# A change to a kernel

A Trainium2 kernel in Tile for eight cores. Each change is traced through the code before it is run; then its result is given, and at the end why.

## The inputs

From the reference program:

~~~python
kernel_name = 'mk_audio_tower_d1_tok_aud1d512_c5a754'
~~~

The reference program's inputs, by name, type and shape, before any split over the cores:

~~~text
x: bfloat16 [64, 80000]
L0_attn_Wk: bfloat16 [512, 32]
L0_attn_bk: bfloat16 [32]
L0_attn_Wq: bfloat16 [512, 32]
L0_attn_bq: bfloat16 [32]
L0_attn_Wv: bfloat16 [512, 512]
L0_attn_bv: bfloat16 [512]
L0_attn_set_weights: bfloat16 [4]
L0_attn_pos_freqs: bfloat16 [8]
L0_attn_Wg: bfloat16 [512, 512]
L0_attn_bg: bfloat16 [512]
L0_attn_pos_weight: bfloat16 [1]
L0_attn_Wo: bfloat16 [512, 512]
L0_attn_bo: bfloat16 [512]
L0_ffn_Wg: bfloat16 [512, 16]
L0_ffn_bg: bfloat16 [16]
L0_ffn_We: bfloat16 [16, 512, 512]
L0_ffn_be: bfloat16 [16, 512]
~~~

## The kernel

This version passes the check below. Lines that stand in the diff are not repeated here, as marked.

~~~python
import numpy as np
import ml_dtypes
import concourse.bass as bass
from concourse import mybir
from concourse.libnrt import PhysicalAddress, logical_to_physical_core_id, get_dma_mask_from_physical
BF = mybir.dt.bfloat16
F32 = mybir.dt.float32
U32 = mybir.dt.uint32
ACT = mybir.ActivationFunctionType
ALU = mybir.AluOpType
ENG = mybir.EngineType
PI = 3.1415925
NTOK = 157
PADT = 160
EPS = 1e-5
def input_shard_spec():
    return {"x": (("core_a", "core_b", "hbm"), None)}
def _consts():
    n = 512
    k = np.arange(n)[:, None].astype(np.float64)
    t = np.arange(n)[None, :].astype(np.float64)
    D = np.cos(np.pi * (2.0 * t + 1.0) * k / (2.0 * n))
    s = np.full((n, 1), np.sqrt(2.0 / n))
    s[0, 0] = np.sqrt(1.0 / n)
    D = (s * D).astype(np.float32).astype(np.float64)
    dbar = D.mean(0)
    Dc = D - dbar[None, :]
    bf = ml_dtypes.bfloat16
    c = {}
    c["dt"] = np.stack([D[0::2, :256].T, D[1::2, :256].T]).astype(np.float32).astype(bf)
    M = np.concatenate([0.5 * (Dc[:, :256] + Dc[:, 511:255:-1]), 0.5 * (Dc[:, :256] - Dc[:, 511:255:-1])], 1)
    c["dc"] = np.ascontiguousarray(M.reshape(4, 128, 4, 8, 16).transpose(3, 1, 0, 2, 4).reshape(8, 128, 256)).astype(np.float32).astype(bf)
    tp = np.arange(128)[:, None]
    tt = np.arange(PADT)[None, :]
    main = (tp <= tt).astype(np.float32)
    p = np.arange(128)
    bd = np.zeros((128, 4, 32), np.float32)
    for q in range(128):
        bd[q, q // 32, q % 32:] = 1.0
    valid = np.zeros((128, 4), np.float32)
    for q in range(128):
        if q % 32 < NTOK - 128:
            valid[q, q // 32] = 1.0
    c["cb"] = np.concatenate([np.eye(128), main, bd.reshape(128, 128), valid, np.ones((128, 1)), np.zeros((128, 3))], 1).astype(np.float32).astype(bf)
    f = np.zeros((128, 16 + 320 + 16), np.float32)
    cosrow = (p % 64) < 32
    f[:, 0] = np.where(cosrow, -1.0, 1.0)
    f[:, 1] = np.where(cosrow, -PI / 2, 0.0)
    f[:, 2] = np.where((p % 16) < 8, 0.25, 0.0)
    sidx = (p % 32) // 8
    for q in range(128):
        f[q, 3 + sidx[q]] = 1.0
        f[q, 7 + q // 32] = 1.0
    f[:, 11] = -0.5
    f[:, 12] = 0.5
    f[:, 16:176] = np.arange(PADT)[None, :]
    f[:, 176:336] = 1.0 / np.sqrt((np.arange(PADT)[None, :] + 1.0) * 8.0)
    f[:, 336:352] = np.arange(16)[None, :]
    c["cf"] = f
    c["dbar"] = dbar.astype(np.float32)[None, :].astype(bf)
    return c
def kernel(tc, ins, outs):
    nc = tc.nc
    out = outs[0]
    x = ins["x"]
    P = {k[3:]: v for k, v in ins.items() if k.startswith("L0_")}
    C = {k: nc.inline_tensor(v, name="c_" + k) for k, v in _consts().items()}
    V, S, G, T = nc.vector, nc.scalar, nc.gpsimd, nc.tensor
    We = P["ffn_We"]
# ... lines 70 to 76 stand in the diff
            return psp.tile([128, 512], F32, name=name, tag="P", bufs=5)
        def pst():
# ... lines 79 to 85 stand in the diff
            e.dma_start(out=xg[g][:, 0:4, :], in_=x[4 * g:4 * g + 4, 0:65536].rearrange("b (p f) -> p b f", f=512))
            for j in range(4):
                e2.dma_start(out=xg[g][32 * j:32 * j + 28, 4, :],
                             in_=x[4 * g + j, 65536:156 * 512].rearrange("(p f) -> p f", f=512))
            e2.dma_start(out=xg[g][28:128:32, 4, 0:128], in_=x[4 * g:4 * g + 4, 156 * 512:80000])
        cb = cst.tile([128, 424], BF, name="cb")
        cf = cst.tile([128, 352], F32, name="cf")
# ... lines 93 to 111 stand in the diff
        nc.sync.dma_start(out=dt[:], in_=C["dt"].rearrange("e (c p) k -> p (e c) k", p=128))
        def bcast(name, vec, n):
            t = cst.tile([128, n], BF, name=name)
            G.dma_start(out=t[:], in_=vec[None, :].to_broadcast([128, n]))
            return t
        bcol = cst.tile([128, 4], BF, name="bcol")
        for i, b in enumerate(("bk", "bk", "bq", "bq")):
            G.dma_start(out=bcol[32 * i:32 * i + 32, 0:1], in_=P["attn_" + b][:, None])
        bgc = cst.tile([128, 4], BF, name="bgc")
        with nc.allow_non_contiguous_dma(reason="small bias"):
            G.dma_start(out=bgc[:], in_=P["attn_bg"].rearrange("(c p) -> p c", p=128))
        fr = cst.tile([128, 1], BF, name="fr")
        for o in (64, 72):
            G.dma_start(out=fr[o:o + 8, :], in_=P["attn_pos_freqs"][:, None])
        bv = bcast("bv", P["attn_bv"], 512)
        bo = bcast("bo", P["attn_bo"], 512)
        sw = bcast("sw", P["attn_set_weights"], 4)
        pw = bcast("pw", P["attn_pos_weight"], 1)
# ... lines 130 to 146 stand in the diff
            dn = wrk.tile(shape, F32, name=nm + "dn")
# ... lines 148 to 175 stand in the diff
        fkq = fkv[:, :, 0:128]
        fv = fkv[:, :, 128:640]
        fg = fgt[:, :, :]
        def fw():
            pk_ = ps("pfk")
            for k in range(4):
                T.matmul(pk_[0:64, 0:64], lhsT=dc[:, k, :], rhs=wkq[:, k, :], start=(k == 0), stop=(k == 3))
            V.tensor_copy(fsl[:, 0:128].rearrange("p (a b n) -> p a b n", a=2, b=2),
                          pk_[0:64, 0:64].rearrange("p (a n) -> p a n", a=2)[:, :, None, :].to_broadcast([64, 2, 2, 32]))
            for n, w in ((128, wv), (640, wg)):
                pp = ps("pf")
# ... lines 187 to 192 stand in the diff
                    cc.remote_dma_broadcast_einops(dst[:], src, remote_sem=cc.sems[n], repeat="R (c p) f -> S (R p) c f", sizes={"c": 4})
                for n, (dst, src) in enumerate(parts):
                    cc.wait_inc(cc.sems[n], 16, acquire=[dst[:]])
        def late_loads():
            V.tensor_copy(wo[0:1, 0, 0:1], fkv[0:1, 0, 0:1])
            nc.sync.dma_start(out=wo[:], in_=wr(P["attn_Wo"]))
        kT = [cst.tile([128, 4, 160], BF, name=f"kT{g}") for g in range(2)]
        qT = [cst.tile([128, 4, 160], BF, name=f"qT{g}") for g in range(2)]
        amat = [cst.tile([128, 5, 160], BF, name=f"amat{g}") for g in range(2)]
        atl = [cst.tile([128, 2, 4, 32], BF, name=f"atl{g}") for g in range(2)]
        def prep():
            frf = cst.tile([128, 1], F32, name="frf")
            V.tensor_copy(frf[64:80, :], fr[64:80, :])
            pf = cst.tile([128, 160], F32, name="pf")
            pr = cst.tile([128, 160], F32, name="pr")
            h = slice(64, 80)
            V.tensor_scalar(pf[h, :], cf[h, 16:176], frf[h, :], cf[h, 2:3], ALU.mult, ALU.add)
            V.tensor_scalar(pr[h, :], pf[h, :], 12582912.0, None, ALU.add)
            V.tensor_scalar(pr[h, :], pr[h, :], 12582912.0, None, ALU.subtract)
            V.tensor_tensor(pf[h, :], pf[h, :], pr[h, :], ALU.subtract)
            pk = cst.tile([128, 160], BF, name="pk")
            S.activation(pk[h, :], pf[h, :], ACT.Sin, scale=2 * PI)
            pq = cst.tile([128, 160], BF, name="pq")
            V.scalar_tensor_tensor(pq[h, :], pk[h, :], cs[h, :], cf[h, 176:336], ALU.mult, ALU.mult)
            pqn = cst.tile([128, 160], BF, name="pqn")
            V.scalar_tensor_tensor(pqn[h, :], pk[h, :], csh[h, :], cf[h, 176:336], ALU.mult, ALU.mult)
            for g in range(2):
                V.tensor_copy(kT[g][h, :, :], pk[h, None, :].to_broadcast([16, 4, 160]))
                V.tensor_copy(qT[g][h, :, :], pqn[h, None, :].to_broadcast([16, 4, 160]))
            pa = ps("pa")
            T.matmul(pa[:, 0:160], lhsT=pk[h, 0:128], rhs=pq[h, :], start=True, stop=True)
            pb = ps("pb")
            pkt = cst.tile([128, 4, 32], BF, name="pkt")
            V.tensor_copy(pkt[h, :, :], pk[h, None, 128:160].to_broadcast([16, 4, 32]))
            T.matmul(pb[:, 0:128], lhsT=pkt[h, :, :].rearrange("p a b -> p (a b)"),
                     rhs=pq[h, None, 128:160].to_broadcast([16, 4, 32]), start=True, stop=True)
            for g in range(2):
                G.tensor_copy(amat[1][:, 4, :], amat[0][:, 4, :]) if g else V.tensor_tensor(amat[g][:, 4, :], pa[:, 0:160], maskm, ALU.mult)
                G.tensor_copy(atl[1][:, 1, :, :], atl[0][:, 1, :, :]) if g else V.tensor_tensor(atl[g][:, 1, :, :].rearrange("p a b -> p (a b)"), pb[:, 0:128], maskbd, ALU.mult)
# ... lines 232 to 238 stand in the diff
        kTt = two([128, 4, 32], "kTt")
        idx = two([128, 4, 8], "idx", U32)
        gate = two([128, 4], "gate", F32)
        gatet = two([128, 2], "gatet", F32)
        r1, s1, nm1, ssq1, mu1 = (two([128, 5], n, F32) for n in ("r1", "s1", "nm1", "ssq1", "mu1"))
        r2, ssq2, sm2, mu2 = (two([128, 6], n, F32) for n in ("r2", "ssq2", "sm2", "mu2"))
# ... lines 245 to 257 stand in the diff
            V.tensor_tensor(var, mu, mu, ALU.mult)
            V.scalar_tensor_tensor(var, ssq, 1.0 / 512, var, ALU.mult, ALU.subtract)
            V.tensor_scalar(var, var, EPS, None, ALU.add)
# ... lines 261 to 293 stand in the diff
            for c in range(4):
                T.matmul(o, lhsT=fkq[:, c, :], rhs=xT[g][:, c, 2 * u:2 * u + 2, :], start=(c == 0), stop=(c == 3))
            t = wrk.tile([128, 320], F32, name="tkq")
            S.activation(t[:], o, ACT.Tanh, bias=bkq[:])
            V.scalar_tensor_tensor(t[:], t[:], cf[:, 0:1], t[:], ALU.mult, ALU.max)
            S.activation(kT[g][0:64, 2 * u:2 * u + 2, :], t[0:64, :].rearrange("p (b t) -> p b t", b=2), ACT.Sin,
                         scale=PI, bias=cf[0:64, 1:2])
            q = wrk.tile([128, 2, 160], BF, name="qraw")
            S.activation(q[64:128, :, :], t[64:128, :].rearrange("p (b t) -> p b t", b=2), ACT.Sin,
                         scale=PI, bias=cf[64:128, 1:2])
            V.tensor_tensor(qT[g][0:64, 2 * u:2 * u + 2, :], q[64:128, :, :],
                            wn[64:128, None, :].to_broadcast([64, 2, 160]), ALU.mult)
        def vval(g, i):
            if vv[g] is None:
                alloc(vv, g, "vv")
            pp = ps("pv")
            for c in range(4):
                T.matmul(pp[:], lhsT=tok(xT[g], xTt[g], c, i), rhs=fv[:, c, :], start=(c == 0), stop=(c == 3))
            V.tensor_tensor(vv[g][:, i, :], pp[:], bv[:], ALU.add)
        def gt(g, u, d):
            if th[g] is None:
                alloc(th, g, "th", (128, 4, 4, 160))
            pp = ps("pg")
            for c in range(4):
                T.matmul(pp[:, 0:320], lhsT=fg[:, c, 128 * d:128 * d + 128], rhs=xT[g][:, c, 2 * u:2 * u + 2, :],
                         start=(c == 0), stop=(c == 3))
            S.activation(th[g][:, d, 2 * u:2 * u + 2, :], pp[:, 0:320].rearrange("p (b t) -> p b t", b=2), ACT.Tanh,
                         scale=0.5, bias=bg2[:, d:d + 1])
        def am(g, u):
            pp = ps("pA")
            for b in range(2):
                T.matmul(pp[:, 160 * b:160 * b + 160], lhsT=kT[g][0:80, 2 * u + b, 0:128], rhs=qT[g][0:80, 2 * u + b, :],
                         start=(b == 0), stop=(b == 1), skip_group_check=True)
            V.tensor_tensor(amat[g][:, 2 * u:2 * u + 2, :], pp[:, 0:320].rearrange("p (b t) -> p b t", b=2),
                            maskm[:, None, :].to_broadcast([128, 2, 160]), ALU.mult)
        def amt(g):
            pp = ps("pAt")
            G.tensor_copy(kTt[g][0:80, :, :], kT[g][0:80, :, 128:160])
            T.matmul(pp[:, 0:128], lhsT=kTt[g][0:80, :, :].rearrange("p a b -> p (a b)"), rhs=qT[g][0:80, :, 128:160], start=True, stop=True)
            V.tensor_tensor(atl[g][:, 0, :, :].rearrange("p a b -> p (a b)"), pp[:, 0:128], maskbd, ALU.mult)
        def hs(g, i):
            if base[g] is None:
                alloc(base, g, "base")
            pp = ps("ph")
            for e in range(2):
# ... lines 339 to 348 stand in the diff
            pp = pst2()
            dsl = slice(128 * d, 128 * d + 128)
            for b in range(2):
                j = 2 * u + b
                T.matmul(pp[:, b, 0:320], lhsT=vv[g][:, j, dsl], rhs=amat[g][:, j:5:4 - j, :], start=True, stop=False,
                         skip_group_check=True)
                T.matmul(pp[:, b, 0:320].rearrange("p (s t) -> p s t", s=2)[:, :, 128:160],
                         lhsT=vv[g][:, 4, dsl], rhs=atl[g][:, :, j, :], start=False, stop=True, skip_group_check=True)
            tm = wrk.tile([128, 2, 160], F32, name="tm")
            V.scalar_tensor_tensor(tm[:], th[g][:, d, 2 * u:2 * u + 2, :], 1.0, pp[:, :, 0:160], ALU.add, ALU.mult)
            V.tensor_tensor(tg[g][:, d, 2 * u:2 * u + 2, :], tm[:], pp[:, :, 160:320], ALU.add)
            G.tensor_copy(tgt[g][:, d, 64 * u:64 * u + 64].rearrange("p (j t) -> p j t", j=2), tg[g][:, d, 2 * u:2 * u + 2, 128:160])
        def rows(g, u):
            return slice(0, 128) if g == 0 else slice(64 * u, 64 * u + 64)
        def wout(g, i, u=0):
            if h1[g] is None:
                alloc(h1, g, "h1")
            pp = ps("po")
            if i < 4:
                q = slice(0, 128)
                k = (1, 2, 4, 5)[i]
                for d in range(4):
                    T.matmul(pp[:], lhsT=tg[g][:, d, i, 0:128], rhs=wo[:, d, :], start=(d == 0), stop=(d == 3))
            else:
                q = rows(g, u)
                k = 3 * u
                for d in range(4):
                    T.matmul(pp[q, :], lhsT=tgt[g][:, d, q], rhs=wo[:, d, :], start=(d == 0), stop=(d == 3),
                             tile_position=(0, q.start))
            V.scalar_tensor_tensor(h1[g][q, i, :], pp[q, :], 1.0, base[g][q, i, :], ALU.mult, ALU.add, accum_out=sm2[g][q, k:k + 1])
            j1 = wrk.tile([128, 512], BF, name="junka", bufs=1)
            S.activation(j1[q, :], h1[g][q, i, :], ACT.Square, accum_out=ssq2[g][q, k:k + 1])
        def stats2(g, u):
            sl = slice(3 * u, 3 * u + 3)
            V.tensor_scalar(mu2[g][:, sl], sm2[g][:, sl], 1.0 / 512, None, ALU.mult)
            var = wrk.tile([128, 6], F32, name="var2")
            rstd(var[:, sl], ssq2[g][:, sl], mu2[g][:, sl], r2[g][:, sl], 3)
        def t2(g, i, u=0):
            if xn[g] is None:
                alloc(xn, g, "xn")
                alloc(xnT, g, "xnT", (128, 5, 4, 128))
            q, k = (slice(0, 128), (1, 2, 4, 5)[i]) if i < 4 else (rows(g, u), 3 * u)
            V.tensor_scalar(xn[g][q, i, :], h1[g][q, i, :], mu2[g][q, k:k + 1], r2[g][q, k:k + 1], ALU.subtract, ALU.mult)
            pt = pst()
            for c in range(4):
                T.transpose(pt[:, c, q], xn[g][q, i, 128 * c:128 * c + 128], ident[q, q])
            S.copy(xnT[g][:, i, :, q], pt[:, :, q])
        def logits(g, u):
            pm = ps("pm")
            j0 = 2 * u
            q = rows(g, u)
            for c in range(4):
                csl = slice(128 * c, 128 * c + 128)
                T.matmul(pm[:, 2 * c:2 * c + 2], lhsT=xn[g][q, 4, csl], rhs=validt[q, j0:j0 + 2], start=(c == 0), stop=False,
                         skip_group_check=True)
            for j in range(2):
                for c in range(4):
                    csl = slice(128 * c, 128 * c + 128)
                    T.matmul(pm[:, 2 * c + j:2 * c + j + 1], lhsT=xn[g][:, j0 + j, csl], rhs=ones, start=False,
                             stop=(j == 1 and c == 3), skip_group_check=True)
            mh = wrk.tile([128, 8], BF, name="mh")
            ml = wrk.tile([128, 8], BF, name="ml")
            V.tensor_copy(mh[:], pm[:, 0:8])
            V.tensor_tensor(ml[:], pm[:, 0:8], mh[:], ALU.subtract)
            pl = ps("pl")
            n = 0
            for j in range(2):
                for m in (mh, ml):
                    for c in range(4):
                        T.matmul(pl[:, 16 * j:16 * j + 16], lhsT=m[:, 2 * c + j:2 * c + j + 1].to_broadcast([128, 128]),
                                 rhs=fwg[:, c, :], start=(n == 0), stop=(n == 15), skip_group_check=True)
                        n += 1
            lg = wrk.tile([128, 2, 16], F32, name="lg")
            V.scalar_tensor_tensor(lg[:], pl[:, 0:32].rearrange("p (a b) -> p a b", a=2), 1.0 / NTOK,
                                   fbg[:, None, :].to_broadcast([128, 2, 16]), ALU.mult, ALU.add)
            mx = wrk.tile([128, 2, 8], F32, name="mx")
            for j in range(2):
                V.max(mx[:, j, :], lg[:, j, :])
                V.max_index(idx[g][:, j0 + j, :], mx[:, j, :], lg[:, j, :])
# ... lines 428 to 437 stand in the diff
            gs = gate[g][:, j0:j0 + 2]
            V.reduce_sum(gs, ex[:], axis=mybir.AxisListType.X)
            V.reciprocal(gs, gs)
            js = slice(0, 4) if g == 0 else slice(j0, j0 + 2)
            if g or u:
                gj = wrk.tile([128, 4], F32, name="gj")
                V.tensor_tensor(gj[:, js], gate[g][:, js], cf[:, 7 + js.start:7 + js.stop], ALU.mult)
                V.reduce_sum(gatet[g][:, u:u + 1], gj[:, js], axis=mybir.AxisListType.X)
        def ff(g, j):
            if ot[g] is None:
                alloc(ot, g, "ot")
# ... lines 449 to 455 stand in the diff
            p = rows(g, u)
            pp = ps("pyt")
            for c in range(5):
                for j in js:
                    q = slice(32 * j, 32 * j + 32)
                    if c < 4:
# ... lines 462 to 473 stand in the diff
                rootp = logical_to_physical_core_id(root, arm.node_id_4, trn_type="TRN2")
                pa_ = PhysicalAddress.from_phys(rootp, node_id=arm.node_id_4)
                m = get_dma_mask_from_physical(arm.pa.phys, rootp)
# ... lines 477 to 490 stand in the diff
                            nc.sync.dma_start(out=ov[4 * g + i, 0:128, 0, :], in_=ot[g][:, i, :])
# ... lines 492 to 504 stand in the diff
            for k, l in enumerate(lists):
                for n, f in enumerate(l):
# ... lines 507 to 524 stand in the diff
        inter([(vval, 0, i) for i in ORD], [(am, 0, 0), (am, 0, 1), (amt, 0)])
        inter([(gt, 0, u, d) for u in range(2) for d in W4])
        inter([(av, 0, u, d) for u in range(2) for d in W4],
              [(kq, 1, u) for u in range(2)] + [(gt, 1, u, d) for u in range(2) for d in W4])
        wout(0, 4)
        wout(0, 0)
        wout(0, 1)
        stats2(0, 0)
        wout(0, 2)
        wout(0, 3)
# ... lines 535 to 575 stand in the diff
~~~

## The check

Each version is built for the chip and then run in the instruction-level simulator with its race detector on. The run must end, and the outputs must be finite and agree with the reference within bounds. A version can fail by a data race, a semaphore race, a deadlock, NaN or inf, wrong values, a read of memory that it has not written, or a refusal by the build. The simulator fills memory that was never written with NaN and refuses most reads of bytes that still belong to an earlier tile. Tile gives a tile its slot at its first write; tiles of one tag take their slots in the order in which the code first writes them, while other ready work may be reordered; a deadlock over slots is found when the kernel is built.

## Change 1, to the kernel above

~~~diff
--- before.py
+++ after.py
@@ -70,7 +70,6 @@
     with tc.sbuf_pool(name="cst", bufs=1) as cst, \
          tc.sbuf_pool(name="wrk", bufs=2) as wrk, \
          tc.sbuf_pool(name="wep", bufs=6) as wep, \
-         tc.tile_pool(name="dram", bufs=1, space=bass.MemoryType.DRAM) as dpool, \
          tc.psum_pool(name="ps", bufs=1) as psp:
         S.preload_act_table_set("silu_and_others")
         def ps(name="ps"):
@@ -79,7 +78,7 @@
             return psp.tile([128, 4, 128], BF, name="pst", tag="A", bufs=1)
         def pst2():
             return psp.tile([128, 2, 512], F32, name="pst2", tag="T", bufs=1)
-        xg = [cst.tile([128, 5, 512], BF, name=f"xg{g}", tag="g5", bufs=18) for g in range(2)]
+        xg = [cst.tile([128, 5, 512], BF, name=f"xg{g}", tag="L", bufs=8) for g in range(2)]
         for g in range(2):
             V.memset(xg[g][:, 4, :], 0.0)
         def load_x(g, e, e2):
@@ -93,19 +92,19 @@
         dbar = cst.tile([128, 512], BF, name="dbarb")
         dc = cst.tile([128, 4, 64], BF, name="dcs")
         dt = cst.tile([128, 4, 256], BF, name="dts")
-        wv = cst.tile([128, 4, 512], BF, name="wv", tag="g5", bufs=18)
-        wg = cst.tile([128, 4, 512], BF, name="wg", tag="g5", bufs=18)
+        wv = cst.tile([128, 4, 512], BF, name="wv", tag="L", bufs=8)
+        wg = cst.tile([128, 4, 512], BF, name="wg", tag="L", bufs=8)
         wo = cst.tile([128, 4, 512], BF, name="wo")
         wkq = cst.tile([128, 4, 64], BF, name="wkq")
         wr = lambda w: w.rearrange("(c p) d -> p c d", p=128)
+        S.dma_start(out=dbar[:], in_=C["dbar"][0:1, :].to_broadcast([128, 512]))
         load_x(0, nc.sync, S)
-        S.dma_start(out=dbar[:], in_=C["dbar"][0:1, :].to_broadcast([128, 512]))
+        nc.sync.dma_start(out=wv[:], in_=wr(P["attn_Wv"]))
+        nc.sync.dma_start(out=wg[:], in_=wr(P["attn_Wg"]))
         pid = nc.sync.partition_id()
         nc.sync.dma_start(out=dc[:].rearrange("p k m -> p (k m)"), in_=C["dc"][bass.ds(pid, 1), :, :].rearrange("e p m -> p (e m)"))
         nc.sync.dma_start(out=wkq[:, :, 0:32], in_=wr(P["attn_Wk"]))
         nc.sync.dma_start(out=wkq[:, :, 32:64], in_=wr(P["attn_Wq"]))
-        nc.sync.dma_start(out=wv[:], in_=wr(P["attn_Wv"]))
-        nc.sync.dma_start(out=wg[:], in_=wr(P["attn_Wg"]))
         nc.sync.dma_start(out=cf[:], in_=C["cf"][:, :])
         nc.sync.dma_start(out=cb[:], in_=C["cb"][:, :])
         load_x(1, nc.sync, nc.sync)
@@ -130,17 +129,13 @@
         fbg = bcast("fbg", P["ffn_bg"], 16)
         fwg = cst.tile([128, 4, 16], BF, name="fwg")
         nc.sync.dma_start(out=fwg[:], in_=wr(P["ffn_Wg"]))
+        bea = cst.tile([16, 512], BF, name="bea")
+        nc.sync.dma_start(out=bea[:], in_=P["ffn_be"][:, :])
         ident = cb[:, 0:128]
         maskm = cb[:, 128:288]
         maskbd = cb[:, 288:416]
         validt = cb[:, 416:420]
         ones = cb[:, 420:421]
-        bkq = cst.tile([128, 1], F32, name="bkq")
-        V.tensor_copy(bkq[:], bcol[:, 0:1])
-        onesr = cst.tile([1, 128], BF, name="onesr")
-        V.memset(onesr[:], 1.0)
-        bg2 = cst.tile([128, 4], F32, name="bg2")
-        V.tensor_scalar(bg2[:], bgc[:], 0.5, None, ALU.mult)
         def exp_neg(dst, z, shape, nm):
             th = wrk.tile(shape, F32, name=nm + "th")
             S.activation(th[:], z, ACT.Tanh, scale=0.5)
@@ -148,28 +143,33 @@
             V.tensor_scalar(dn[:], th[:], -1.0, 1.0, ALU.mult, ALU.add)
             V.reciprocal(dn[:], dn[:])
             V.scalar_tensor_tensor(dst, th[:], 1.0, dn[:], ALU.add, ALU.mult)
+        bkq = cst.tile([128, 1], F32, name="bkq")
+        bg2 = cst.tile([128, 4], F32, name="bg2")
         swf = cst.tile([128, 4], F32, name="swf")
-        V.tensor_copy(swf[:], sw[:])
         swm = cst.tile([128, 1], F32, name="swm")
-        V.reduce_max(swm[:], swf[:], axis=mybir.AxisListType.X)
-        V.tensor_scalar(swf[:], swf[:], swm[:], None, ALU.subtract)
         swe = cst.tile([128, 4], F32, name="swe")
-        exp_neg(swe[:], swf[:], [128, 4], "sw")
         sws = cst.tile([128, 1], F32, name="sws")
-        V.reduce_sum(sws[:], swe[:], axis=mybir.AxisListType.X)
-        V.reciprocal(sws[:], sws[:])
         wsel = cst.tile([128, 1], F32, name="wsel")
         wsj = cst.tile([128, 4], F32, name="wsj")
-        V.tensor_tensor(wsj[:], swe[:], cf[:, 3:7], ALU.mult)
-        V.reduce_sum(wsel[:], wsj[:], axis=mybir.AxisListType.X)
-        V.tensor_scalar(wsel[:], wsel[:], sws[:], 0.5, ALU.mult, ALU.mult)
         wn = cst.tile([128, 160], BF, name="wn")
-        V.tensor_scalar(wn[:], cf[:, 176:336], wsel[:], None, ALU.mult)
         cs = cst.tile([128, 1], F32, name="cs")
-        S.activation(cs[:], pw[:], ACT.Tanh, scale=0.5)
-        V.tensor_scalar(cs[:], cs[:], 0.5, 0.5, ALU.mult, ALU.add)
         csh = cst.tile([128, 1], F32, name="csh")
-        V.tensor_scalar(csh[:], cs[:], -0.5, None, ALU.mult)
+        def prep0():
+            V.tensor_copy(bkq[:], bcol[:, 0:1])
+            V.tensor_scalar(bg2[:], bgc[:], 0.5, None, ALU.mult)
+            V.tensor_copy(swf[:], sw[:])
+            V.reduce_max(swm[:], swf[:], axis=mybir.AxisListType.X)
+            V.tensor_scalar(swf[:], swf[:], swm[:], None, ALU.subtract)
+            exp_neg(swe[:], swf[:], [128, 4], "sw")
+            V.reduce_sum(sws[:], swe[:], axis=mybir.AxisListType.X)
+            V.reciprocal(sws[:], sws[:])
+            V.tensor_tensor(wsj[:], swe[:], cf[:, 3:7], ALU.mult)
+            V.reduce_sum(wsel[:], wsj[:], axis=mybir.AxisListType.X)
+            V.tensor_scalar(wsel[:], wsel[:], sws[:], 0.5, ALU.mult, ALU.mult)
+            V.tensor_scalar(wn[:], cf[:, 176:336], wsel[:], None, ALU.mult)
+            S.activation(cs[:], pw[:], ACT.Tanh, scale=0.5)
+            V.tensor_scalar(cs[:], cs[:], 0.5, 0.5, ALU.mult, ALU.add)
+            V.tensor_scalar(csh[:], cs[:], -0.5, None, ALU.mult)
         fkv = cst.tile([128, 4, 640], BF, name="fkv")
         fgt = cst.tile([128, 4, 512], BF, name="fgt")
         fsl = cst.tile([64, 1152], BF, name="fsl")
@@ -187,6 +187,7 @@
                 for k in range(4):
                     T.matmul(pp[0:64, :], lhsT=dc[:, k, :], rhs=w[:, k, :], start=(k == 0), stop=(k == 3))
                 S.copy(fsl[:, n:n + 512], pp[0:64, :])
+        def bcast_f():
             parts = ((fkv, fsl[:, 0:640]), (fgt, fsl[:, 640:1152]))
             with tc.collective(replica_groups=[list(range(8))], shared_outs=[f[:] for f, _ in parts], sems=2, alternate_barrier_sems=True) as cc:
                 for n, (dst, src) in enumerate(parts):
@@ -232,7 +233,7 @@
         def two(shape, nm, dtype=BF):
             return [cst.tile(shape, dtype, name=f"{nm}{g}") for g in range(2)]
         def big(nm, n=5):
-            return [cst.tile([128, n, 512], BF, name=f"{nm}{g}", tag="g5", bufs=18) for g in range(2)]
+            return [cst.tile([128, n, 512], BF, name=f"{nm}{g}", tag="g5", bufs=11) for g in range(2)]
         xT = two([128, 4, 4, 160], "xT")
         xTt = two([128, 4, 128], "xTt")
         tgt = two([128, 4, 128], "tgt")
@@ -245,13 +246,17 @@
         pmt = two([128, 4], "pmt", F32)
         base, vv, tg, th, h1, xn, xnT, ot = ([None, None] for _ in range(8))
         wes = [[None] * 4, [None] * 4]
-        bes = [[None] * 4, [None] * 4]
-        land = [[dpool.tile([7, 128, 512], BF, name=f"land{g}{i}") for i in range(5)] for g in range(2)]
+        ohT = two([16, 4, 128], "ohT")
+        land = {}
+        def alloc_land(chunks):
+            for ch in chunks:
+                land[ch] = cst.tile([128, 7, 512], BF, name="land%d%d%d" % ch, tag="L", bufs=8)
+            return [land[ch][:] for ch in chunks]
         for g in range(2):
             G.memset(ssq2[g][:], 0.0)
             G.memset(sm2[g][:], 0.0)
         def alloc(lst, g, nm, shape=(128, 5, 512)):
-            lst[g] = cst.tile(list(shape), BF, name=f"{nm}{g}", tag="g5", bufs=18)
+            lst[g] = cst.tile(list(shape), BF, name=f"{nm}{g}", tag="g5", bufs=11)
         def tok(t, tt, c, i):
             return t[:, c, i, 0:128] if i < 4 else tt[:, c, :]
         def rstd(var, ssq, mu, r, n):
@@ -261,33 +266,39 @@
             G.tensor_tensor(r, var, cf[:, 11:12].to_broadcast([128, n]), ALU.pow)
         ORD = (4, 0, 1, 2, 3)
         W4 = range(4)
-        def stats1(g):
-            for i in (4, 0, 1, 2, 3):
-                j1 = wrk.tile([128, 512], BF, name="junka", bufs=1)
-                S.activation(j1[:], xg[g][:, i, :], ACT.Square, accum_out=ssq1[g][:, i:i + 1])
-                j2 = wrk.tile([128, 512], BF, name="junkv", bufs=1)
-                V.scalar_tensor_tensor(j2[:], xg[g][:, i, :], 1.0, dbar[:], ALU.mult, ALU.mult, accum_out=mu1[g][:, i:i + 1])
+        uvs = [cst.tile([128, 5, 512], BF, name=f"uv{g}", tag="L", bufs=8) for g in range(2)]
+        xss = {}
+        def sq(g, i):
+            j1 = wrk.tile([128, 512], BF, name="junka", bufs=1)
+            S.activation(j1[:], xg[g][:, i, :], ACT.Square, accum_out=ssq1[g][:, i:i + 1])
+        def mean1(g, i):
+            j2 = wrk.tile([128, 512], BF, name="junkv", bufs=1)
+            V.scalar_tensor_tensor(j2[:], xg[g][:, i, :], 1.0, dbar[:], ALU.mult, ALU.mult, accum_out=mu1[g][:, i:i + 1])
+        def fold(E, g, i, m):
+            E.tensor_tensor(uvs[g][:, i, 256 * m:256 * m + 256], xg[g][:, i, 0:256], xg[g][:, i, 511:255:-1],
+                            ALU.subtract if m else ALU.add)
+        def r1calc(g):
             var = wrk.tile([128, 5], F32, name="var1")
             rstd(var[:], ssq1[g][:], mu1[g][:], r1[g][:], 5)
+            return var
+        def s1calc(g, var):
             V.tensor_tensor(s1[g][:], var[:], r1[g][:], ALU.mult)
             V.tensor_scalar(s1[g][:], s1[g][:], 1.0, None, ALU.add)
             V.scalar_tensor_tensor(nm1[g][:], mu1[g][:], -1.0, r1[g][:], ALU.mult, ALU.mult)
-        uvs = [cst.tile([128, 5, 512], BF, name=f"uv{g}", tag="g5", bufs=18) for g in range(2)]
-        def fold(g):
-            for i in ORD:
-                V.tensor_tensor(uvs[g][:, i, 0:256], xg[g][:, i, 0:256], xg[g][:, i, 511:255:-1], ALU.add)
-                G.tensor_tensor(uvs[g][:, i, 256:512], xg[g][:, i, 0:256], xg[g][:, i, 511:255:-1], ALU.subtract)
-        def tr(g, i):
-            xs = wrk.tile([128, 512], BF, name="xs", bufs=3)
-            V.tensor_scalar(xs[:], uvs[g][:, i, :], r1[g][:, i:i + 1], None, ALU.mult)
+        def scale(g, i):
+            xss[g, i] = wrk.tile([128, 512], BF, name="xs", bufs=4)
+            V.tensor_scalar(xss[g, i][:], uvs[g][:, i, :], r1[g][:, i:i + 1], None, ALU.mult)
+        def tr(g, i, E):
             pt = pst()
             for c in range(4):
-                T.transpose(pt[:, c, :], xs[:, 128 * c:128 * c + 128], ident)
+                T.transpose(pt[:, c, :], xss[g, i][:, 128 * c:128 * c + 128], ident)
+            f = S.copy if E is S else E.tensor_copy
             if i < 4:
-                (S.copy if g == 0 and i != 1 else V.tensor_copy)(xT[g][:, :, i, 0:128], pt[:])
+                f(xT[g][:, :, i, 0:128], pt[:])
             else:
-                V.tensor_copy(xTt[g][:], pt[:])
-                G.tensor_copy(xT[g][:, :, :, 128:160], xTt[g][:].rearrange("p c (j t) -> p c j t", j=4))
+                f(xTt[g][:], pt[:])
+        def trt(g):
+            G.tensor_copy(xT[g][:, :, :, 128:160], xTt[g][:].rearrange("p c (j t) -> p c j t", j=4))
         def kq(g, u):
             pk_ = ps("pkq")
             o = pk_[:, 0:320]
@@ -339,10 +350,13 @@
                 for c in range(2):
                     T.matmul(pp[:, 256 * e:256 * e + 256], lhsT=tok(xT[g], xTt[g], 2 * e + c, i), rhs=dt[:, 2 * e + c, :],
                              start=(e == 0 and c == 0), stop=(c == 1), skip_group_check=True)
-            bs = wrk.tile([128, 512], BF, name="bs")
+            bs = wrk.tile([128, 512], BF, name="bs", bufs=4)
             S.activation(bs[:].rearrange("p (k e) -> p e k", e=2), pp[:].rearrange("p (e k) -> p e k", e=2), ACT.Identity,
                          scale=s1[g][:, i:i + 1], bias=nm1[g][:, i:i + 1])
-            G.tensor_tensor(base[g][:, i, :], bs[:], bo[:], ALU.add)
+            bss[g, i] = bs
+        bss = {}
+        def hsb(g, i):
+            G.tensor_tensor(base[g][:, i, :], bss[g, i][:], bo[:], ALU.add)
         def av(g, u, d):
             if tg[g] is None:
                 alloc(tg, g, "tg", (128, 4, 4, 160))
@@ -428,10 +442,15 @@
                 iv = nc.sync.value_load(idx[g][0:1, j0 + j, 0:1], min_val=0, max_val=15)
                 w = wep.tile([128, 4, 512], BF, name="we")
                 nc.sync.dma_start(out=w[:], in_=We[bass.ds(iv, 1), :, :].rearrange("e (c p) d -> p (e c) d", p=128))
-                b = wep.tile([1, 512], BF, name="be")
-                nc.sync.dma_start(out=b[:], in_=P["ffn_be"][bass.ds(iv, 1), :])
                 wes[g][j0 + j] = w
-                bes[g][j0 + j] = b
+            ixf = wrk.tile([128, 2, 1], F32, name="ixf")
+            V.tensor_copy(ixf[:], idx[g][:, j0:j0 + 2, 0:1])
+            oh = wrk.tile([128, 2, 16], BF, name="oh")
+            V.tensor_tensor(oh[:], cf[:, None, 336:352].to_broadcast([128, 2, 16]), ixf[:].to_broadcast([128, 2, 16]), ALU.is_equal)
+            po = pst()
+            for j in range(2):
+                T.transpose(po[0:16, j, :], oh[:, j, :], ident)
+            S.copy(ohT[g][:, j0:j0 + 2, :], po[0:16, 0:2, :])
             V.tensor_tensor(lg[:], lg[:], mx[:, :, 0:1].to_broadcast([128, 2, 16]), ALU.subtract)
             ex = wrk.tile([128, 2, 16], F32, name="ex")
             exp_neg(ex[:], lg[:], [128, 2, 16], "eg")
@@ -449,7 +468,7 @@
             pp = ps("py")
             for c in range(4):
                 T.matmul(pp[:], lhsT=xnT[g][:, j, c, :], rhs=wes[g][j][:, c, :], start=(c == 0), stop=False)
-            T.matmul(pp[:], lhsT=onesr[:, :], rhs=bes[g][j][:], start=False, stop=True)
+            T.matmul(pp[:], lhsT=ohT[g][:, j, :], rhs=bea[:], start=False, stop=True)
             V.scalar_tensor_tensor(ot[g][:, j, :], pp[:], gate[g][:, j:j + 1], h1[g][:, j, :], ALU.mult, ALU.add)
         def fft(g, u=1):
             js = range(4) if g == 0 else range(2 * u, 2 * u + 2)
@@ -462,12 +481,10 @@
                         T.matmul(pp[q, :], lhsT=xnT[g][:, 4, c, q], rhs=wes[g][j][:, c, :], start=(c == 0), stop=False,
                                  tile_position=(0, 32 * j))
                     else:
-                        T.matmul(pp[q, :], lhsT=onesr[:, q], rhs=bes[g][j][:], start=False, stop=True, tile_position=(0, 32 * j))
+                        T.matmul(pp[q, :], lhsT=ohT[g][:, j, q], rhs=bea[:], start=False, stop=True, tile_position=(0, 32 * j))
             V.scalar_tensor_tensor(ot[g][p, 4, :], pp[p, :], gatet[g][p, u:u + 1], h1[g][p, 4, :], ALU.mult, ALU.add)
         ov = out.rearrange("(r b) t d -> b t r d", b=8)
-        orr = out.rearrange("(r b) t d -> b r t d", b=8)
-        ort = out.rearrange("(r b) t d -> r b t d", b=8)
-        def send(cc, lst):
+        def send(cc, lst0, lst):
             for arm in tc.SwitchCoreId([ENG.Pool, ENG.SP], n=128):
                 r = arm.logical % 8
                 root = arm.logical - r
@@ -477,14 +494,14 @@
                 if r:
                     for g, i, u in lst:
                         q = slice(0, 128) if i < 4 else rows(g, u)
-                        cc.remote_dma(land[g][i][r - 1, q, :], ot[g][q, i, :], remote_sem=cc.sems[CH.index((g, i, u))], pid=pa_.pnc,
+                        cc.remote_dma(land[g, i, u][q, r - 1, :], ot[g][q, i, :], remote_sem=cc.sems[lst0.index((g, i, u))], pid=pa_.pnc,
                                       routing_id=pa_.rid, dma_engine_mask=m)
                 else:
                     tot = 0
                     for k in range(1, 8):
                         ph = logical_to_physical_core_id(root + k, arm.node_id_4, trn_type="TRN2")
                         tot += bin(get_dma_mask_from_physical(ph, rootp)).count("1")
-                    cc.wait_entry_barrier(synchronizes=[t[:] for l in land for t in l])
+                    cc.wait_entry_barrier(synchronizes=[land[ch][:] for ch in lst0])
                     for g, i, u in lst:
                         js = range(4) if g == 0 else range(2 * u, 2 * u + 2)
                         if i < 4:
@@ -492,13 +509,12 @@
                         else:
                             for j in js:
                                 nc.sync.dma_start(out=ov[4 * g + j, 128:NTOK, 0, :], in_=ot[g][32 * j:32 * j + NTOK - 128, 4, :])
-                        cc.wait_inc(cc.sems[CH.index((g, i, u))], tot, acquire=[land[g][i][:]])
+                        cc.wait_inc(cc.sems[lst0.index((g, i, u))], tot, acquire=[land[g, i, u][:]])
                         if i < 4:
-                            nc.sync.dma_start(out=orr[4 * g + i, 1:8, 0:128, :], in_=land[g][i][:, :, :])
+                            nc.sync.dma_start(out=ov[4 * g + i, 0:128, 1:8, :], in_=land[g, i, u][:])
                         else:
-                            q = slice(js[0], js[-1] + 1)
-                            nc.sync.dma_start(out=ort[1:8, 4 * g + q.start:4 * g + q.stop, 128:NTOK, :],
-                                              in_=land[g][i][:].rearrange("r (j t) d -> r j t d", j=4)[:, q, 0:NTOK - 128, :])
+                            for j in js:
+                                nc.sync.dma_start(out=ov[4 * g + j, 128:NTOK, 1:8, :], in_=land[g, i, u][32 * j:32 * j + NTOK - 128, :, :])
         CH = [(0, 0, 0), (0, 1, 0), (0, 2, 0), (0, 3, 0), (0, 4, 1), (1, 0, 0), (1, 1, 0), (1, 4, 0), (1, 2, 0), (1, 3, 0), (1, 4, 1)]
         def inter(*lists):
             items = []
@@ -507,18 +523,48 @@
                     items.append(((n + 0.5) / len(l), k, f))
             for _, _, f in sorted(items, key=lambda t: t[:2]):
                 f[0](*f[1:])
-        stats1(0)
-        fold(0)
-        fw()
-        for i in ORD:
-            tr(0, i)
-        stats1(1)
-        fold(1)
+        MAIN = range(4)
+        with tc.manual_schedule(engines={ENG.DVE, ENG.Activation, ENG.Pool}):
+            for i in (0, 1, 2, 3, 4):
+                sq(0, i)
+                fold(V, 0, i, 0)
+                fold(G, 0, i, 1)
+            for i in (0, 1, 2, 3, 4):
+                mean1(0, i)
+            v0 = r1calc(0)
+            fw()
+            for i in ORD:
+                scale(0, i)
+            s1calc(0, v0)
+            bcast_f()
+            tr(0, 4, V)
+            trt(0)
+            for i in MAIN:
+                fold(V, 1, i, 0)
+                fold(G, 1, i, 1)
+                tr(0, i, S)
+            for i in MAIN:
+                mean1(1, i)
+                sq(1, i)
+                hs(0, i)
+            fold(V, 1, 4, 0)
+            fold(G, 1, 4, 1)
+            mean1(1, 4)
+            sq(1, 4)
+            hsb(0, 0)
+            hs(0, 4)
+            v1 = r1calc(1)
+            prep0()
+            for i in ORD:
+                scale(1, i)
+            s1calc(1, v1)
+            tr(1, 4, V)
+            trt(1)
+            for i in MAIN:
+                tr(1, i, S if i % 2 else V)
+            for i in (1, 2, 3, 4):
+                hsb(0, i)
         late_loads()
-        for i in ORD:
-            hs(0, i)
-        for i in ORD:
-            tr(1, i)
         prep()
         for u in range(2):
             kq(0, u)
@@ -535,41 +581,45 @@
         stats2(0, 1)
         inter([(am, 1, 0), (am, 1, 1), (amt, 1)])
         inter([(vval, 1, i) for i in ORD])
-        t2(0, 4)
-        t2(0, 0)
-        t2(0, 1)
-        logits(0, 0)
-        t2(0, 2)
-        t2(0, 3)
-        logits(0, 1)
-        with tc.collective(replica_groups=[list(range(8))], shared_outs=[t[:] for l in land for t in l], sems=11, alternate_barrier_sems=True) as cc:
-            inter([(av, 1, 0, d) for d in W4], [(hs, 1, i) for i in ORD])
-            ff(0, 0)
-            ff(0, 1)
-            wout(1, 4, 0)
-            wout(1, 0)
-            wout(1, 1)
-            stats2(1, 0)
-            send(cc, CH[0:2])
-            inter([(av, 1, 1, d) for d in W4], [(ff, 0, 2), (ff, 0, 3), (fft, 0)])
-            t2(1, 4, 0)
-            t2(1, 0)
-            t2(1, 1)
-            logits(1, 0)
-            send(cc, CH[2:5])
-            wout(1, 4, 1)
-            wout(1, 2)
-            wout(1, 3)
-            stats2(1, 1)
-            ff(1, 0)
-            ff(1, 1)
-            fft(1, 0)
-            t2(1, 4, 1)
-            t2(1, 2)
-            t2(1, 3)
-            logits(1, 1)
-            send(cc, CH[5:8])
-            ff(1, 2)
-            ff(1, 3)
-            fft(1, 1)
-            send(cc, CH[8:11])
+        with tc.manual_schedule(engines={ENG.SP}):
+            t2(0, 4)
+            t2(0, 0)
+            t2(0, 1)
+            logits(0, 0)
+            t2(0, 2)
+            t2(0, 3)
+            logits(0, 1)
+            A = CH[0:8]
+            B = CH[8:11]
+            with tc.collective(replica_groups=[list(range(8))], shared_outs=alloc_land(A), sems=8, alternate_barrier_sems=True) as cc:
+                inter([(av, 1, 0, d) for d in W4], [(hs, 1, i) for i in ORD], [(hsb, 1, i) for i in ORD])
+                ff(0, 0)
+                ff(0, 1)
+                wout(1, 4, 0)
+                wout(1, 0)
+                wout(1, 1)
+                stats2(1, 0)
+                send(cc, A, CH[0:2])
+                inter([(av, 1, 1, d) for d in W4], [(ff, 0, 2), (ff, 0, 3), (fft, 0)])
+                t2(1, 4, 0)
+                t2(1, 0)
+                t2(1, 1)
+                logits(1, 0)
+                send(cc, A, CH[2:5])
+                wout(1, 4, 1)
+                wout(1, 2)
+                wout(1, 3)
+                stats2(1, 1)
+                ff(1, 0)
+                ff(1, 1)
+                fft(1, 0)
+                t2(1, 4, 1)
+                t2(1, 2)
+                t2(1, 3)
+                logits(1, 1)
+                send(cc, A, CH[5:8])
+            with tc.collective(replica_groups=[list(range(8))], shared_outs=alloc_land(B), sems=3, alternate_barrier_sems=True) as cc:
+                ff(1, 2)
+                ff(1, 3)
+                fft(1, 1)
+                send(cc, B, B)
~~~

### Trace

1. The diff, in order.
- `dpool` goes. `xg`, `wv`, `wg` move from tag `g5` (18 slots) to tag `L` (8 slots).
- The `dbar`, `wv`, `wg` loads are issued earlier.
- `bea` [16,512] is new; `onesr` and the `be` tiles go.
- The small vector work moves into `prep0`, and the broadcast into `bcast_f`.
- `g5` falls to 11 slots. `land` becomes SBUF tiles [128,7,512] in `L`. `ohT` is new.
- `stats1`/`fold`/`tr` split into `sq`, `mean1`, `fold`, `r1calc`, `s1calc`, `scale`, `tr`, `trt`. `xs` and `bs` get 4 slots. `hsb` is split off.
- `logits` builds a one-hot; `ff` and `fft` use it with `bea`.
- `send` takes `lst0`; its output DMAs are reshaped.
- The main order gains `manual_schedule` over DVE, ACT and Pool, later over SP, and two final collectives (8 and 3 sems).

2. SBUF space. `L` costs 8 x 7168 = 57344 and `g5` 11 x 5120 = 56320, so 113664.
- Early constants from `cb` to `wkq` add 10448: 124112.
- `bv`, `bo`, `bea`, `fwg`, `fbg` and five padded small tiles add 3392: 127504. Ten scalars and `wn` add 640: 128144.
- `fkv`, `fgt`, `fsl` add 11520: 139664. `kT`, `qT`, `amat`, `atl` add 9344: 149008. `prep` adds 2528: 151536.
- The `two` tiles, `ohT` included, add 17920: 169456. `wep` adds 6 x 4096: 194032.
- `wrk`: `junka`, `junkv`, `xs`, `bs` 10240; `tkq`, `qraw`, `tm` 6400; small ones about 1792: 212464.
The Trainium skill's SBUF page gives about 208 KiB usable, 212992 bytes. It fits by a few hundred bytes, which is thin: a further reservation of that size would break it, and none is printed.

3. Slots of `L`. First writes: `xg0`, `xg1`, `wv`, `wg`, `uv0`, `uv1`, six of eight. `alloc_land(A)` takes eight: two free slots, then six whose last readers are `sq`/`mean1`/`fold`, `fw` and `scale`. Those all precede it and wait on nothing in `A`. `alloc_land(B)` takes three, needing three landings of `A` released, whose last readers are the root's output DMAs in the earlier sends. No `A` transfer depends on `B`, so there is no cycle.

4. Slots of `g5`, in write order: `base0, vv0, th0, tg0, th1, h1_0, vv1, xn0, xnT0, tg1, base1` fill eleven. `ot0` is twelfth; by then `av(0)` and `wout(0)` have finished with `base0, vv0, th0, tg0`. Those four serve `ot0, h1_1, xn1, xnT1`. `ot1` is sixteenth and finds `xn0`, `th1` or `vv1` dead by `ff(1,0)`. Each release is earlier in code than the need.

5. `for i in ORD: scale(0, i)` makes five `xs` tiles with `bufs=4`, all before `tr(0, 4, V)`. Can the fifth ever start? It needs `xss[0,4]` released by four transposes. Those run on PE, which is not in `engines={ENG.DVE, ENG.Activation, ENG.Pool}`; their inputs are the first scale, `ident`, and the single `A` bank, unused until then. They need no DVE instruction after the first scale, so they can go ahead and free the slot. The copy `f(xTt[g][:], pt[:])` reads PSUM and does not hold `xs`.

6. Second round. Tile 6, `scale(1,4)`, needs `xss[0,0]`, whose transposes need bank `A` emptied by `tr(0,4,V)`, earlier on DVE. Tile 10, `scale(1,3)`, needs `xss[1,4]`, whose transposes need `tr(0,3,S)`, earlier on ACT. Both are satisfiable.

7. `bs` has 4 slots: `hs(0,0..3)` fill them, and `hsb(0, 0)` stands before `hs(0, 4)`. Pool has only `fold(G,1,4,1)` ahead of it, whose input is `xg1`. In the later `inter`, equal fractions sort by list number, so `hs(1,i)` precedes `hsb(1,i)`, and `bss` is filled first.

8. Moved producers. `prep0` writes `bkq`, `bg2`, `wn`, `cs`, `csh` before `prep`, `kq` and `gt`. `s1calc(0)` precedes `hs(0,*)`, and `var` is kept in `v0`. `r1calc(1)` follows all five `mean1(1)` and `sq(1)`. `trt(0)` follows `tr(0,4,V)`, so `xT` columns 128:160 are written before `kq`.

9. Bias. `idx` is computed on all 128 partitions because `pl` is broadcast over columns, so `oh[:, j, :]` has identical rows and its transpose gives `ohT[e, j, t] = (e == idx)`. Multiplying [16,128] by `bea` [16,512] selects the expert's row. The tail slice `ohT[g][:, j, q]` is [16,32] at output partitions 32j, matching `tile_position`. `po[0:16, j, :]` takes bf16 into a bf16 PSUM tile, as a transpose requires; the pairs are unit-step and even. The comparison is SBUF only.

10. Landing. The sender writes `land[q, r-1, :]` from `ot[q, i, :]`. The root reads [128,7,512] into `ov[.., 0:128, 1:8, :]`, the same shape. Tail for (1,4,0): rows 0:64 are written; rows 0:29 and 32:61 are read. For (1,4,1): rows 64:128 are written; rows 64:93 and 96:125 are read. No unwritten row is read.

11. Semaphores. `lst0.index` gives 0..7 in `A` and 0..2 in `B`, matching `sems=8` and `sems=3`; `tot` still counts seven senders. Could a sender write a `B` landing over `A` bytes still being read? `shared_outs=alloc_land(B)` ties the entry to slot release on the root. The barrier's internals are not printed; `alternate_barrier_sems=True` is set in all three collectives.

12. SP order. Root waits in `send` depend on peers' `ff` results, which need nothing from the root beyond entry and its slice of the earlier broadcast in `bcast_f`. `logits(1,1)` is the seventh and eighth `we`, needing `ff(0,0)`, `ff(0,1)` and `fft(0)`, all earlier.

13. Weighing. No fault followed from a step. The riskiest new access is a remote write into reused `L` slots in `B`, closed by the entry barrier over `shared_outs=alloc_land(B)`. Thin SBUF space and the five-scale queue are the residual doubts. The forecast is a pass.

Verdict before the run: it passes the check (chance of passing: 77 in 100).

### Result

The version passed the check.

## Why change 1 passed

A near version deadlocked:

~~~text
concourse.bass_interp.DeadlockException: Deadlock detected!
Tile land110_1077 (needed by I-1079, InstRemoteDMABroadcastHostgenTriggerAnt from kernel.py::593) is waiting for a slot of tag 'L' of pool 'cst' (bufs=8); only 7 of that tag's slots are held (by land000_1071, land010_1072, land020_1073, land030_1074, land041_1075, land100_1076, uv1_230).
Tile bs_402 (needed by I-403, InstActivation from kernel.py::354) is waiting for a slot of tag 'bs' (without tag= or offset=, a tile's tag is its name) of pool 'wrk' (bufs=4); all of that tag's slots are held by bs_356, bs_367, bs_378, bs_389.
[cut]
~~~

From that version to this one:

~~~diff
--- before.py
+++ after.py
@@ -552,4 +552,5 @@
             mean1(1, 4)
             sq(1, 4)
+            hsb(0, 0)
             hs(0, 4)
             v1 = r1calc(1)
@@ -562,5 +563,5 @@
             for i in MAIN:
                 tr(1, i, S if i % 2 else V)
-            for i in ORD:
+            for i in (1, 2, 3, 4):
                 hsb(0, i)
         late_loads()
~~~

The place closest to breaking is the four-slot tag of `bs = wrk.tile([128, 512], BF, name="bs", bufs=4)`. Under `tc.manual_schedule(engines={ENG.DVE, ENG.Activation, ENG.Pool})`, `hs(0,0)` to `hs(0,3)` fill all four slots. `hs(0, 4)` needs a fifth tile, and only an `hsb` on Pool releases one. The added `hsb(0, 0)` precedes it in code, its inputs being ready, so one slot frees.

In the near version every `hsb` came after, in the loop `for i in ORD`, whose first item is `hsb(0,4)`. That reads the very tile `hs(0, 4)` cannot get, and fixed Pool order keeps `hsb(0,0)` behind it. A second loop closes as well: `prep0` puts a Tanh behind `hs(0, 4)` on ACT; DVE's `exp_neg` waits for it ahead of `scale(1, i)` and `tr(1, 4, V)`; Pool's `trt(1)` waits for that copy and stands before the loop.

The message shows it: `bs_402` waits while `bs_356`, `bs_367`, `bs_378` and `bs_389` hold all slots. The `land110_1077` line is likely downstream: `uv1_230` is still held because `scale(1, i)` never completes. That line counts only 7 of the 8 slots as held, but the instruction needs all eight for `alloc_land(A)`, so this hold alone is enough to keep it waiting.

The rule, from the code and message: in a fixed engine order, a slot's release must not stand behind its next taker.

On a chip. No chip run of this version is shown, and a pass in the simulator leaves that open.

The trace in hindsight. Step 7 decided it: `hsb(0, 0)` stands before `hs(0, 4)`. It did not follow the cycle that line prevents.

Step 7 is false in "Pool has only `fold(G,1,4,1)` ahead of it": `trt(0)`, the earlier Pool folds and the Pool power in `rstd` are ahead too; none waits on the fifth `bs`.

Step 4 is false in "tg1, base1": the fractions are 0.1 for `hsb(1,4)` and 0.125 for `av(1,0,0)`, so `base1` is written first. The count of eleven stands.

Step 2 is false in "from `cb` to `wkq` add 10448": it pads the small tiles to 32 bytes but leaves `cb` at 848. Padded to 864, the group is 10464 and the sum 212480, still a few hundred bytes below about 208 KiB, so the fit stands. Step 11 rested on the barrier's unprinted internals. The pass settles for the checker the doubts over space, the five-scale queue and the reused `L` slots.

To carry over. When a change fixes engine order with `manual_schedule` and splits a tile's writer from its reader, count the writers before the first releasing reader against `bufs`, and check that the reader is not behind the next writer in any fixed queue.
